# Transformer layers: windowed attention, routed experts, full attention, sine feed-forward

A Trainium2 kernel in Tile, and a series of changes to it. Each change is traced through the code, then its result is given.

The kernel runs windowed attention, a feed-forward layer of E = 8 experts, full attention and a sine feed-forward layer in turn. In `experts`, each of the first seven experts finds a threshold on its scores in NR = 11 rounds: VectorE counts in `count`, TensorE sums the counts into `tot`, and VectorE forms the next word `f`. Each round also advances the `serve` generators through `run_due`, which turn a selection into row indices and gather rows into `xe`, and the generator `values`, which multiplies the gathered rows by the expert's weights. In `experts`, every pool gives a tag a fixed number of slots, and while all of them are held a tile's first write waits until an earlier tile of its tag has been released by all its accesses. Under `with tc.manual_schedule():` each engine works through its instructions in the order in which these interleaved generators write them.

## The inputs

The reference program's inputs, by name, type and shape:

~~~text
L0_attn_x: float32 [16, 512, 128]
L0_attn_w_qkv: float32 [3072, 128]
L0_attn_w_out: float32 [128, 1024]
L0_ffn_centroids: float32 [8, 128]
L0_ffn_ln_g: float32 [128]
L0_ffn_ln_b: float32 [128]
L0_ffn_w1: float32 [8, 128, 512]
L0_ffn_b1: float32 [8, 512]
L0_ffn_w2: float32 [8, 512, 128]
L0_ffn_b2: float32 [8, 128]
L1_attn_Wqkv: float32 [128, 384]
L1_attn_bqkv: float32 [384]
L1_attn_Wout: float32 [128, 128]
L1_attn_bout: float32 [128]
L1_ffn_W1: float32 [128, 512]
L1_ffn_b1: float32 [512]
L1_ffn_quantum_phases: float32 [512]
L1_ffn_quantum_weights_real: float32 [512]
L1_ffn_quantum_weights_imag: float32 [512]
L1_ffn_W2: float32 [512, 128]
L1_ffn_b2: float32 [128]
~~~

## The kernel

This version passes the check below. Parts that the changes do not touch are left out, as marked.

~~~python
import math
from contextlib import ExitStack
import numpy as np
import concourse.bass as bass
import concourse.tile as tile
from concourse import mybir
from concourse._compat import with_exitstack
from concourse.masks import make_identity
F32 = mybir.dt.float32
I32 = mybir.dt.int32
F32R = mybir.dt.float32r
BF16 = mybir.dt.bfloat16
AF = mybir.ActivationFunctionType
ALU = mybir.AluOpType
AX = mybir.AxisListType
PSUM = bass.MemoryType.PSUM
AFTER = mybir.DependencyInfo(mybir.DependencyClass.Sync, mybir.DependencyReason.DATA)
DRAM = bass.MemoryType.DRAM
P = 128
B, T, C = 16, 512, 128
NTB = T // P
NT = B * NTB
LN_EPS = 1e-5
RMS_EPS = 1e-6
H0, D0, WIN = 16, 64, 32
QT = 64
KW = QT + WIN
NEG = -1e30
E, FF = 8, 512
CAP = B * T // E
FC = FF // P
SHIFTS = list(range(29, 1, -3)) + [0]
NR = len(SHIFTS)
NCAND = 8
HR = 32
FAR = 3.4028234663852886e38
H1, D1 = 16, 8
NG, NJ, PADH = 4, 4, 32
SCALE1 = D1 ** -0.5
TWO_PI = 2.0 * math.pi
INV_2PI = 1.0 / TWO_PI
ROUND = 12582912.0
PI_A = 6.28125
PI_B = TWO_PI - PI_A
PI_IN = 3.1415925
TURN = 6.283185
def constants():
    t = np.arange(T, dtype=np.float32)
    def angles(d):
        inv = (1.0 / np.float32(10000.0) ** (np.arange(0, d, 2, dtype=np.float32) / np.float32(d))).astype(np.float32)
        return np.outer(t, inv).astype(np.float32).T
    a = angles(D0)
    rope0 = np.tile(np.stack([np.cos(a), np.sin(a)], 1), (4, 1, 1))
    a = angles(D1)
    rope1 = np.stack([np.cos(a), np.sin(a)], 1)
    rope1 = np.tile(np.repeat(rope1, H1 // 4, 0), (8, 1, 1))
    q, k = np.arange(QT)[:, None], np.arange(KW)[None, :]
    inside = (k >= q) & (k <= q + WIN)
    mask = np.stack([inside & (k + QT * i >= WIN) for i in range(T // QT)], 1)
    mask = np.where(mask, 0.0, NEG).reshape(QT, NTB, 2, KW).transpose(0, 2, 1, 3)
    mask = np.concatenate([mask, mask])
    i = np.arange(P)
    tri = i[:, None] < i[None, :]
    c, g = i // B, i % B
    u = (c.astype(np.uint32) << SHIFTS[0]).astype(np.uint32)
    first = np.where(c == 0, 0, np.where(u >> 31, u ^ np.uint32(1 << 31), ~u))
    steps = [first] + [np.where(c < 4, c, 0) << x if x == 0 else c << x for x in SHIFTS[1:]]
    steps = np.stack(steps, 1).astype(np.uint32).view(np.int32)
    cc = np.arange(NCAND)
    weight = np.stack([np.where((cc > 0) & ((cc < 4) | (x > 0)), 2.0 ** x, 0.0) for x in SHIFTS])
    weight = np.tile(weight.reshape(1, -1), (P, 1))
    pick = c[:, None] == cc[None, :]
    same = c[:, None] == c[None, :]
    lower = same & (g[:, None] < g[None, :])
    hr = np.tile(np.arange(HR)[None, :], (P, 1))
    slot = i[:, None] + P * cc[None, :]
    route = np.concatenate([weight, pick, same, lower, tri, hr, hr + 1, slot, i[:, None]], 1)
    f = np.float32
    return {
        "c_rope0": rope0.astype(f), "c_rope1": rope1.astype(f), "c_mask": mask.astype(f),
        "c_steps": steps, "c_route": route.astype(f),
    }
class Net:
    def __init__(self, ctx, tc, a):
        self.tc, self.nc, self.a = tc, tc.nc, a
        self.keep = ctx.enter_context(tc.tile_pool(name="keep", bufs=1))
        self.small = ctx.enter_context(tc.tile_pool(name="small", bufs=3))
    def const(self, shape, name, dtype=F32):
        return self.keep.tile(shape, dtype, name=name, tag=name)
def per_token(ap, n=P):
    return ap.unsqueeze(2).to_broadcast([ap.shape[0], ap.shape[1], n])
def stats(net, x4, name):
    nc, k = net.nc, x4.shape[1]
    st = net.small.tile([P, k, 6], F32, name=f"st_{name}", tag="st")
    mv = net.small.tile([P, k, 2], F32, name=f"mv_{name}", tag="mv")
    for j in range(k):
        nc.vector.bn_stats(st[:, j, :], x4[:, j, :])
        nc.vector.bn_aggr(mv[:, j, :], st[:, j, :])
    return mv
def coeffs(net, mv, mul, add, name, r=None, nm=None):
    nc, k = net.nc, mv.shape[1]
    v = net.small.tile([P, k], F32, name=f"v_{name}", tag="cv")
    if r is None:
        r = net.small.tile([P, k], F32, name=f"r_{name}", tag="cr")
        nm = net.small.tile([P, k], F32, name=f"nm_{name}", tag="cnm")
    nc.vector.tensor_scalar(v, mv[:, :, 1], mul, add, op0=ALU.mult, op1=ALU.add)
    nc.gpsimd.tensor_tensor(r, v, net.mhalf[:, 0:1].to_broadcast([P, k]), ALU.pow)
    nc.vector.scalar_tensor_tensor(nm, mv[:, :, 0], -1.0, r, op0=ALU.mult, op1=ALU.mult)
    return r, nm
def scaled(net, out4, x4, r, nm):
    for j in range(x4.shape[1]):
        net.nc.vector.tensor_scalar(
            out4[:, j, :], x4[:, j, :], r[:, j : j + 1], nm[:, j : j + 1], op0=ALU.mult, op1=ALU.add
        )
def normed(net, pool, x4, name, mul=1.0, add=LN_EPS):
    r, nm = coeffs(net, stats(net, x4, name), mul, add, name)
    z = pool.tile([P, x4.shape[1], C], F32, name=f"z_{name}", tag="z")
    scaled(net, z, x4, r, nm)
    return z
def add_normed(net, pool, x4, o4, name):
    z = normed(net, pool, o4, name)
    net.nc.gpsimd.tensor_tensor(x4, x4, z, ALU.add)
def normed_in(net, x4, name, out, scale=None, mul=1.0, add=LN_EPS):
    nc, k = net.nc, x4.shape[1]
    st = net.small.tile([P, k, 6], F32, name=f"st_{name}", tag="st")
    mv = net.small.tile([P, k, 2], F32, name=f"mv_{name}", tag="mv")
# ... lines 127 to 131 left out
    v = net.small.tile([P, k], F32, name=f"v_{name}", tag="cv")
    nc.vector.tensor_scalar(v, mv[:, :, 1], mul, add, op0=ALU.mult, op1=ALU.add)
    r = net.small.tile([P, k], F32, name=f"r_{name}", tag="cr")
    nc.gpsimd.tensor_tensor(r, v, net.mhalf[:, 0:1].to_broadcast([P, k]), ALU.pow)
    yield 2
    nm = net.small.tile([P, k], F32, name=f"nm_{name}", tag="cnm")
    nc.vector.scalar_tensor_tensor(nm, mv[:, :, 0], -1.0, r, op0=ALU.mult, op1=ALU.mult)
    for j in range(k):
        if scale:
            scale(out[:, j, :], x4[:, j, :], r[:, j : j + 1], nm[:, j : j + 1])
        else:
            nc.gpsimd.tensor_scalar(
                out[:, j, :], x4[:, j, :], r[:, j : j + 1], nm[:, j : j + 1], op0=ALU.mult, op1=ALU.add
            )
def run_due(tasks, now):
    for task in list(tasks):
        if task[0] <= now:
            lag = next(task[1], None)
            if lag is None:
                tasks.remove(task)
            else:
                task[0] = now + lag
def transposed(net, psum, z4, name, tag):
    ps = psum.tile([P, T], F32, name=f"tp_{name}", tag=tag)
    for j in range(z4.shape[1]):
        net.nc.tensor.transpose(ps[:, j * P : (j + 1) * P], z4[:, j, :], net.ident)
    return ps
def setup(net):
# ... lines 160 to 195 left out
    with net.tc.tile_pool(name="ps_setup", bufs=1, space=PSUM) as ps:
        pt = ps.tile([P, P], F32, name="pt_cols")
        nc.tensor.transpose(pt, rows, net.ident)
        nc.vector.tensor_copy(net.cols, pt)
    def col(key):
        i, n = net.col_at[key]
        return net.cols[:, i : i + n]
    net.col = col
def windowed_attention(net):
    nc, tc, a = net.nc, net.tc, net.a
    NU, NP, NC = 2 * B, H0 // 4, H0 * D0 // P
    HALF = D0 // 2
    with ExitStack() as ctx:
        wp = ctx.enter_context(tc.tile_pool(name="w0", bufs=1))
        rope = wp.tile([P, 2, T], F32, name="rope0")
        nc.scalar.dma_start(out=rope, in_=a["c_rope0"])
        mask = wp.tile([P, 2, NTB, KW], BF16, name="mask0")
        eye = wp.tile([P, P], BF16, name="eye0")
        nc.vector.tensor_copy(eye, net.ident)
        wqk = wp.tile([P, 2, NG, 2, P], F32, name="wqk")
        wv = wp.tile([P, H0 * D0], F32, name="wv")
        wo = wp.tile([P, NC, C], F32, name="wo0")
        with tc.tile_pool(name="wload", bufs=1) as lp, tc.tile_pool(name="ps_w", bufs=2, space=PSUM) as ps:
            raw_m = lp.tile([P, 2, NTB, KW], F32, name="raw_m")
            nc.scalar.dma_start(out=raw_m, in_=a["c_mask"])
            nc.vector.tensor_copy(mask, raw_m)
            raw = lp.tile([P, 2 * NG, 2, C], F32, name="raw_qk")
# ... lines 223 to 227 left out
            raw_v = lp.tile([P, NC, C], F32, name="raw_v")
            nc.sync.dma_start(out=raw_v, in_=w[2 * H0 * D0 :, :].rearrange("(n p) c -> p n c", p=P))
            raw_o = lp.tile([P, H0 * D0], F32, name="raw_o")
            nc.scalar.dma_start(out=raw_o, in_=a["L0_attn_w_out"])
            for g in range(NG):
                pt = ps.tile([P, 2, 2, P], F32, name=f"pw_{g}", tag="pw")
# ... lines 234 to 237 left out
            for g in range(NC // 4):
                pt = ps.tile([P, 4, P], F32, name=f"pwv_{g}", tag="pw")
# ... lines 240 to 242 left out
            for g in range(NC // 4):
                pt = ps.tile([P, 4, P], F32, name=f"pwo_{g}", tag="pw")
# ... lines 245 to 249 left out
        qT = [wp.tile([P, NP, T], F32, name=f"qT{i}") for i in range(2)]
        kT = [wp.tile([P, NP, WIN + T], F32, name=f"kT{i}") for i in range(2)]
        v_odd = [wp.tile([P, NTB, T], F32, name=f"v_odd{i}") for i in range(2)]
        v_even = [wp.tile([P, NTB, T], F32, name=f"v_even{i}") for i in range(2)]
# ... lines 254 to 256 left out
        tok = ctx.enter_context(tc.tile_pool(name="tok0", bufs=2))
        rp = ctx.enter_context(tc.tile_pool(name="turn0", bufs=2))
        up = ctx.enter_context(tc.tile_pool(name="unit0", bufs=2))
        sp = ctx.enter_context(tc.tile_pool(name="s0", bufs=3))
        dp = ctx.enter_context(tc.tile_pool(name="far0", bufs=3, space=DRAM))
        ps_s = ctx.enter_context(tc.tile_pool(name="ps0_s", bufs=1, space=PSUM))
        ps_q = ctx.enter_context(tc.tile_pool(name="ps0_q", bufs=1, space=PSUM))
        ps_x = ctx.enter_context(tc.tile_pool(name="ps0_x", bufs=3, space=PSUM))
        ps_o = ctx.enter_context(tc.tile_pool(name="ps0_o", bufs=1, space=PSUM))
        xnT, ao, oT, pairs, tasks = {}, {}, {}, {}, []
        def by_scalar(out, x, r, nm):
            nc.scalar.activation(out, x, AF.Identity, bias=nm, scale=r)
        def prepare(b):
            z = tok.tile([P, NTB, C], F32, name=f"z_a{b}", tag="z")
            yield from normed_in(net, net.x[b], f"a{b}", z, by_scalar, 1.0 + RMS_EPS, LN_EPS * RMS_EPS)
            yield 2
            pz = transposed(net, ps_x, z, f"a{b}", "x")
            x = tok.tile([P, T + WIN], F32, name=f"xnT_{b}", tag="xnT")
            nc.scalar.copy(x[:, :T], pz)
            nc.scalar.copy(x[:, T:], pz[:, :WIN])
            xnT[b] = x
        def project(u, kind, g):
            b, half = divmod(u, 2)
            n = f"{u}_{kind}_{g}"
            ps = ps_q.tile([P, 2, T], F32, name=f"pq_{n}", tag="q")
# ... lines 282 to 285 left out
            t1 = rp.tile([P, 2, T], F32, name=f"t1_{n}", tag="t1")
            nc.vector.tensor_tensor(t1, ps, rope[:, 0:1, :].to_broadcast([P, 2, T]), ALU.mult)
            t2 = rp.tile([P, 2, T], F32, name=f"t2_{n}", tag="t2")
            nc.vector.tensor_tensor(t2, ps, rope[:, 1:2, :].to_broadcast([P, 2, T]), ALU.mult)
            far = dp.tile([2, 2, 2, HALF, T], F32, name=f"far_{n}", tag="far")
# ... lines 291 to 299 left out
        def values(u, j):
            b, half = divmod(u, 2)
            pv = ps_x.tile([P, T], F32, name=f"pv_{u}_{j}", tag="x")
# ... lines 303 to 312 left out
        def score(n):
            u, p = divmod(n, NP)
            q, k = qT[u % 2], kT[u % 2]
            s = ps_s.tile([P, 2, T], F32, name=f"s_{n}", tag="s")
# ... lines 317 to 332 left out
            nmax = sp.tile([P, 2, NTB], F32, name=f"nmax_{n}", tag="nmax")
# ... lines 334 to 336 left out
            pr = sp.tile([P, 2, NTB, KW], F32, name=f"pr_{n}", tag="pr")
# ... lines 338 to 343 left out
        def weigh(n):
            pr = pairs[n].rearrange("p r j k -> p (r j) k")
            sums = sp.tile([P, 2 * NTB], F32, name=f"sums_{n}", tag="sums")
            nc.vector.tensor_reduce(sums, pr, AX.X, ALU.add)
            rc = sp.tile([P, 2 * NTB], F32, name=f"rc_{n}", tag="rc")
            nc.vector.reciprocal(rc, sums)
            nc.gpsimd.tensor_tensor(pr, pr, per_token(rc, KW), ALU.mult)
        def turn(n):
            pr = pairs[n]
            prT = sp.tile([P, 2, 2, NTB, QT], F32, name=f"prT_{n}", tag="prT")
            pt = [ps_x.tile([P, 2, NTB, QT], F32, name=f"pt_{n}_{c}", tag="x") for c in range(2)]
            for r in range(2):
                for j in range(NTB):
                    for c in range(2):
                        at = slice(QT * c, QT * c + QT)
                        nc.tensor.transpose(pt[c][:KW, r, j, :], pr[at, r, j, :], net.ident[at, at])
            for c in range(2):
                nc.scalar.copy(prT[:KW, c], pt[c][:KW])
            pairs[n] = prT
        def products(n):
            u, p = divmod(n, NP)
            prT = pairs.pop(n)
            if p == 0:
                oT[u] = up.tile([P, NP, T], F32, name=f"oT_{u}", tag="oT")
            po = ps_o.tile([P, T], F32, name=f"po_{n}", tag="o")
# ... lines 369 to 379 left out
        def project_out(u, part):
            b, half = divmod(u, 2)
            pf = ps_x.tile([P, 2, C], F32, name=f"pf_{u}_{part}", tag="x")
# ... lines 383 to 390 left out
            if half == 0 and part == 0:
                ao[b] = tok.tile([P, NTB, C], F32, name=f"ao_{b}", tag="ao")
# ... lines 393 to 397 left out
        def close(b):
# ... lines 399 to 408 left out
            z = tok.tile([P, NTB, C], F32, name=f"z_e{b}", tag="z")
# ... lines 410 to 414 left out
            nT = tok.tile([P, T], F32, name=f"nT_{b}", tag="nT")
# ... lines 416 to 419 left out
            pe = ps_x.tile([E, T], F32, name=f"pe_{b}", tag="x")
            nc.tensor.matmul(pe, lhsT=net.col("L0_ffn_centroids"), rhs=nT, start=True, stop=True)
            sc = tok.tile([E, T], F32, name=f"sc_{b}", tag="sc")
            nc.vector.tensor_copy(sc, pe)
            nc.sync.dma_start(out=net.scores[:, b, :], in_=sc)
        with tc.manual_schedule():
            for _ in prepare(0):
                pass
            for n in range(-NP - 2, NP * (NU + 2) + 16):
# ... lines 429 to 434 left out
                if ahead < NU:
                    kind, g = ((1, 0), (0, 0), (1, 1), (0, 1))[k]
                    task = project(ahead, kind, g)
                    tasks.append([n + next(task), task])
                if 0 <= u + 1 < NU and p >= 2:
                    values(u + 1, p - 1)
# ... lines 441 to 456 left out
def experts(net):
    nc, tc, a = net.nc, net.tc, net.a
    HT = CAP // 2
    NS = CAP // P
    with ExitStack() as ctx:
        kp = ctx.enter_context(tc.tile_pool(name="route", bufs=1))
        fp = ctx.enter_context(tc.tile_pool(name="field", bufs=1))
        dp = ctx.enter_context(tc.tile_pool(name="field2", bufs=2))
        op = ctx.enter_context(tc.tile_pool(name="own", bufs=2))
        rp = ctx.enter_context(tc.tile_pool(name="round", bufs=2))
        wp = ctx.enter_context(tc.tile_pool(name="ew", bufs=2))
        xp = ctx.enter_context(tc.tile_pool(name="ex", bufs=2))
        ep = ctx.enter_context(tc.tile_pool(name="ee", bufs=1))
        ps_c = ctx.enter_context(tc.tile_pool(name="ps_c", bufs=2, space=PSUM))
        ps_r = ctx.enter_context(tc.tile_pool(name="ps_r", bufs=1, space=PSUM))
        ps_i = ctx.enter_context(tc.tile_pool(name="ps_i", bufs=1, space=PSUM))
        ps_t = ctx.enter_context(tc.tile_pool(name="ps_et", bufs=1, space=PSUM))
        ps_h = ctx.enter_context(tc.tile_pool(name="ps_eh", bufs=2, space=PSUM))
        ps_o = ctx.enter_context(tc.tile_pool(name="ps_eo", bufs=1, space=PSUM))
        with tc.manual_schedule():
            steps = kp.tile([P, NR], I32, name="steps")
            nc.scalar.dma_start(out=steps, in_=a["c_steps"])
            widths = [NR * NCAND, NCAND, P, P, P, HR, HR, NS, 1]
            route = kp.tile([P, sum(widths)], F32, name="route_c")
            nc.scalar.dma_start(out=route, in_=a["c_route"])
            at = np.cumsum([0] + widths)
            weight, pick, same, lower, tri, hr0, hr1, slot_no, row_no = (
                route[:, at[i] : at[i + 1]] for i in range(len(widths))
            )
            owns = {}
            def load_own(e):
                owns[e] = op.tile([P, T], F32, name=f"own_{e}", tag="own")
                nc.scalar.dma_start(
                    out=owns[e],
                    in_=net.scores[e].rearrange("(o b) t -> o b t", o=1).to_broadcast([NCAND, B, T]),
                )
            load_own(0)
            load_own(1)
            ones = fp.tile([P, T], F32, name="ones_row")
            nc.vector.memset(ones, 1.0)
            gone = fp.tile([P, T], F32, name="gone")
            nc.vector.memset(gone, 0.0)
            slots = kp.tile([P, NT], F32, name="slots_f")
            nc.vector.memset(slots, 0.0)
            b1 = net.col("L0_ffn_b1")
            weights = {}
            def load_weights(e):
                w1 = wp.tile([P, FF], F32, name=f"w1_{e}", tag="w1")
                nc.sync.dma_start(out=w1, in_=a["L0_ffn_w1"][e])
                w2 = wp.tile([P, FC, C], F32, name=f"w2_{e}", tag="w2")
                nc.sync.dma_start(out=w2, in_=a["L0_ffn_w2"][e].rearrange("(f p) d -> p f d", p=P))
                b2 = wp.tile([P, 1, C], F32, name=f"b2_{e}", tag="b2")
                nc.sync.dma_start(out=b2[:, 0, :], in_=a["L0_ffn_b2"][e : e + 1, :].to_broadcast([P, C]))
                weights[e] = w1, w2, b2
            def serve(e, take):
                yield 1
                pt = ps_r.tile([P, NTB, B], F32, name=f"pt_{e}", tag="r")
                for q in range(NTB):
                    nc.tensor.transpose(pt[:, q, :], take[:B, q * P : (q + 1) * P], net.ident[:B, :B])
                tk = rp.tile([P, NT], F32, name=f"tk_{e}", tag="tk")
                nc.scalar.copy(tk.rearrange("p (g q) -> p q g", q=NTB), pt)
                yield 1
                pc = ps_r.tile([P, 2, NT], F32, name=f"pc_{e}", tag="r")
                nc.tensor.matmul(pc[:, 0, :], lhsT=tri, rhs=tk, start=True, stop=True)
                nc.tensor.matmul(pc[:, 1, :], lhsT=net.ones, rhs=tk, start=True, stop=True)
                upto = rp.tile([P, NT], F32, name=f"upto_{e}", tag="upto")
                yield 1
                nc.vector.tensor_tensor_scan(upto, ones[:, :NT], pc[:, 1, :], 0.0, op0=ALU.mult, op1=ALU.add)
                rank = rp.tile([P, NT], F32, name=f"rank_{e}", tag="rank")
                nc.vector.tensor_tensor(rank, upto, pc[:, 1, :], ALU.subtract)
# ... lines 527 to 530 left out
                hi = rp.tile([P, NT], F32, name=f"hi_{e}", tag="hi")
                nc.vector.tensor_scalar(
                    hi, rank, 1.0 / HR, -1.0 / HR - 0.5 * (HR - 1) / HR, op0=ALU.mult, op1=ALU.add
                )
                nc.vector.tensor_scalar(hi, hi, ROUND, -ROUND, op0=ALU.add, op1=ALU.add)
                lo = rp.tile([P, NT], F32, name=f"lo_{e}", tag="lo")
                nc.vector.scalar_tensor_tensor(lo, hi, -float(HR), rank, op0=ALU.mult, op1=ALU.add)
                is_lo = dp.tile([P, NT, HR], BF16, name=f"is_lo_{e}", tag="is_lo")
                nc.gpsimd.tensor_tensor(
                    is_lo, per_token(lo, HR), hr1.unsqueeze(1).to_broadcast([P, NT, HR]), ALU.subtract
                )
                nc.scalar.activation(is_lo, is_lo, AF.Square)
                nc.scalar.activation(is_lo, is_lo, AF.Relu, bias=1.0, scale=-1.0)
                is_hi = dp.tile([P, NT, HR], BF16, name=f"is_hi_{e}", tag="is_hi")
                part = NT // 4
                for i in range(4):
                    n = slice(part * i, part * (i + 1))
                    yield 1
                    nc.vector.tensor_tensor(
                        is_hi[:, n, :], per_token(hi[:, n], HR),
                        hr0.unsqueeze(1).to_broadcast([P, part, HR]), ALU.is_equal
                    )
                    nc.scalar.activation(is_hi[:, n, :], is_hi[:, n, :], AF.Copy, scale=row_no)
                yield 1
                before = fp.tile([P, NS, NT], BF16, name=f"before_{e}", tag="before")
                nc.vector.tensor_tensor(
                    before, upto.unsqueeze(1).to_broadcast([P, NS, NT]), per_token(slot_no, NT), ALU.is_le
                )
                yield 1
                nn = rp.tile([P, NS], F32, name=f"nn_{e}", tag="nn")
                nc.vector.tensor_reduce(nn, before, AX.X, ALU.add)
                nc.vector.scalar_tensor_tensor(tk, tk, float(e * CAP - 1), rank, op0=ALU.mult, op1=ALU.add)
                pi = ps_i.tile([P, NS], F32, name=f"pi_{e}", tag="i")
                for i in range(NT // 8):
                    for n in range(8 * i, 8 * i + 8):
                        for k in range(NTB):
                            nc.tensor.matmul(
                                pi[HR * k : HR * (k + 1), :], lhsT=is_lo[:, n, :], rhs=is_hi[:, n, k::NTB],
                                start=(n == 0), stop=(n == NT - 1),
                            )
                    if i == 0:
                        nc.gpsimd.tensor_tensor(slots, slots, tk, ALU.add)
                    yield 1
                idx = kp.tile([P, NS], I32, name=f"idx_{e}", tag=f"idx_{e}")
                nc.vector.scalar_tensor_tensor(idx, nn, float(P), pi, op0=ALU.mult, op1=ALU.add)
                while done[0] < e - 1:
                    yield 1
                xe = xp.tile([P, NS, C], F32, name=f"xe_{e}", tag="xe")
                for i in range(NS):
                    nc.gpsimd.indirect_dma_start(
                        out=xe[:, i, :], out_offset=None, in_=net.seen,
                        in_offset=bass.IndirectOffsetOnAxis(ap=idx[:, i : i + 1], axis=0),
                    )
                    if i % 2:
                        yield 1
                yield 3
                fetched.append((e, xe))
            fetched, done = [], [0]
            def values():
                pieces = 0
                def piece(*args, **kw):
                    nonlocal pieces
                    nc.tensor.matmul(*args, **kw)
                    pieces += 1
                    return pieces % 3 == 0
                for e in range(E):
                    while not fetched:
                        yield
                    which, xe = fetched.pop(0)
                    assert which == e
                    w1, w2, b2 = weights[e]
                    for h in range(2):
                        u = f"{e}_{h}"
                        pz = transposed(net, ps_t, xe[:, 4 * h : 4 * h + 4, :], f"x{u}", "t")
                        xT = ep.tile([P, HT], F32, name=f"xT_{u}", tag="xT")
# ... lines 606 to 609 left out
                        hT = ep.tile([P, FC, HT], F32, name=f"hT_{u}", tag="hT")
                        for f in range(FC):
                            ph = ps_h.tile([P, HT], F32, name=f"ph_{u}_{f}", tag="h")
# ... lines 613 to 621 left out
                        po = ps_o.tile([P, HT // P, C], F32, name=f"po_{u}", tag="o")
# ... lines 623 to 629 left out
                        ho = ep.tile([P, HT // P, C], F32, name=f"ho_{u}", tag="ho")
# ... lines 631 to 634 left out
                        )
                    done[0] += 1
                    if e + 2 < E:
                        load_weights(e + 2)
            load_weights(0)
            load_weights(1)
            tasks, now = [], 0
            worker = values()
            def count(score, f, name):
                hit = dp.tile([P, T], BF16, name=f"hit_{name}", tag="hit")
                cnt = rp.tile([P, 1], F32, name=f"cnt_{name}", tag="cnt")
                nc.vector.tensor_scalar(hit, score, f.bitcast(F32), None, op0=ALU.is_ge, op1=ALU.add, accum_out=cnt)
                tot = ps_c.tile([P, NCAND], F32, name=f"tot_{name}", tag="tot")
                nc.tensor.matmul(tot, lhsT=cnt.to_broadcast([P, P]), rhs=pick, start=True, stop=True)
                return tot
            score = owns[0]
            for e in range(E - 1):
                f, cur = steps[:, 0:1], None
                pre = None
                for r in range(NR):
                    name = f"{e}_{r}"
                    tot = count(score, f, name)
                    if r:
                        new = rp.tile([P, 1], I32, name=f"cur_{name}", tag="cur")
                        nc.vector.tensor_tensor(new, cur, bits, ALU.bitwise_xor)
                        cur = new
                    if r == 0:
                        if e + 1 < E - 1:
                            pre = dp.tile([P, T], F32, name=f"pre_{e}", tag="pre")
                            if e:
                                nc.gpsimd.tensor_tensor(pre, owns.pop(e + 1), gone, ALU.add)
                            else:
                                nc.scalar.copy(pre, owns.pop(1))
                    run_due(tasks, now)
                    next(worker)
                    next(worker)
                    now += 1
                    enough = rp.tile([P, NCAND], F32, name=f"enough_{name}", tag="enough")
                    got = rp.tile([P, 1], F32, name=f"got_{name}", tag="got")
# ... lines 674 to 677 left out
                    bits = rp.tile([P, 1], I32, name=f"bits_{name}", tag="bits")
                    if r == 0:
                        nc.vector.tensor_scalar(bits, got, -2.0 ** 31, None, op0=ALU.add)
                        flip = rp.tile([P, 1], I32, name=f"flip_{name}", tag="flip")
# ... lines 682 to 684 left out
                        cur = flip
                    else:
                        nc.vector.tensor_scalar(bits, got, 1.0, None, op0=ALU.mult)
                    f = rp.tile([P, 1], I32, name=f"f_{name}", tag="f")
                    if r + 1 < NR:
                        nc.vector.tensor_scalar(
                            f, steps[:, r + 1 : r + 2], bits, cur, op0=ALU.bitwise_xor, op1=ALU.bitwise_xor
                        )
                    else:
                        nc.vector.tensor_tensor(f, cur, bits, ALU.bitwise_xor)
                th = f.bitcast(F32)
                n2 = rp.tile([P, 2], F32, name=f"n2_{e}", tag="n2")
                above = fp.tile([P, T], F32, name=f"above_{e}", tag="above")
                nc.vector.tensor_scalar(above, score, th, None, op0=ALU.is_gt, op1=ALU.add, accum_out=n2[:, 0:1])
                equal = fp.tile([P, T], F32, name=f"equal_{e}", tag="equal")
                nc.vector.tensor_scalar(equal, score, th, None, op0=ALU.is_equal, op1=ALU.add, accum_out=n2[:, 1:2])
                pn = ps_c.tile([P, 1], F32, name=f"pn_{e}", tag="tot")
                nc.tensor.matmul(pn, lhsT=same, rhs=n2[:, 0:1], start=True, stop=False)
                nc.tensor.matmul(pn, lhsT=lower, rhs=n2[:, 1:2], start=False, stop=True)
                upto = fp.tile([P, T], F32, name=f"upto_eq{e}", tag="upto_eq")
                nc.vector.tensor_tensor_scan(upto, ones, equal, 0.0, op0=ALU.mult, op1=ALU.add)
                if pre is not None:
                    nc.vector.scalar_tensor_tensor(pre, above, -FAR, pre, op0=ALU.mult, op1=ALU.add)
                open_ = rp.tile([P, 1], F32, name=f"open_{e}", tag="open")
                nc.vector.tensor_scalar(open_, pn, -1.0, float(CAP), op0=ALU.mult, op1=ALU.add)
                nc.vector.scalar_tensor_tensor(equal, upto, open_, equal, op0=ALU.is_le, op1=ALU.mult)
                if pre is not None:
                    nc.vector.scalar_tensor_tensor(pre, equal, -FAR, pre, op0=ALU.mult, op1=ALU.add)
                    score = pre
                nc.gpsimd.tensor_tensor(above, above, equal, ALU.add)
                take = fp.tile([P, T], F32, name=f"take_{e}", tag="take")
                nc.scalar.activation(take, above, AF.Copy, scale=-FAR)
                nc.gpsimd.tensor_tensor(gone, gone, take, ALU.add)
                tasks.append([now, serve(e, above)])
                if e + 2 < E - 1:
                    load_own(e + 2)
            rest = fp.tile([P, T], F32, name="rest", tag="equal")
            nc.vector.tensor_scalar(rest, gone, 0.0, None, op0=ALU.is_equal)
            tasks.append([now + NR, serve(E - 1, rest)])
            going = True
            while tasks or going:
                run_due(tasks, now)
                for _ in range(2):
                    going = next(worker, "done") is None
                now += 1
            nc.vector.tensor_copy(net.slots, slots)
def full_attention(net):
    nc, tc, a = net.nc, net.tc, net.a
    HS, HQ, HD = H1 // 2, H1 // 4, D1 // 2
    KR = 6 * D1
    with ExitStack() as ctx:
        wp = ctx.enter_context(tc.tile_pool(name="w1", bufs=1))
        raw = wp.tile([P, 3, H1, D1], F32, name="raw1")
        nc.sync.dma_start(out=raw, in_=a["L1_attn_Wqkv"].rearrange("c (s h d) -> c s h d", s=3, h=H1))
        rope = wp.tile([P, 2, T], F32, name="rope1")
        nc.scalar.dma_start(out=rope, in_=a["c_rope1"])
        w = wp.tile([P, 2, 2, 2, 2, HD, HQ], F32, name="wqk1")
# ... lines 742 to 747 left out
        bias = wp.tile([P, 2], F32, name="bias1")
# ... lines 749 to 758 left out
        vbias = wp.tile([P, 1, H1 * D1], F32, name="vbias")
# ... lines 760 to 762 left out
        wo = wp.tile([P, C], F32, name="wo1")
        nc.sync.dma_start(out=wo, in_=a["L1_attn_Wout"])
        bout = wp.tile([P, 1, C], F32, name="bout")
        nc.sync.dma_start(
            out=bout[:, 0, :], in_=a["L1_attn_bout"].rearrange("(o c) -> o c", o=1).to_broadcast([P, C])
        )
        ones_row = net.ones[: H1, :]
        qs = [wp.tile([P, HQ, T], F32R, name=f"qs{i}") for i in range(5)]
        ks = [wp.tile([P, HQ, T], F32R, name=f"ks{i}") for i in range(5)]
# ... lines 772 to 780 left out
        VW = D1 + 2
        vs = [wp.tile([P, NTB, VW * H1 + PADH - VW], F32, name=f"vs{i}") for i in range(3)]
        for i in range(3):
            nc.gpsimd.memset(vs[i], 1.0)
        dp = ctx.enter_context(tc.tile_pool(name="far1", bufs=2, space=DRAM))
        tok = ctx.enter_context(tc.tile_pool(name="tok1", bufs=2))
        rp = ctx.enter_context(tc.tile_pool(name="rope1p", bufs=1))
        op = ctx.enter_context(tc.tile_pool(name="out1", bufs=1))
        up = ctx.enter_context(tc.tile_pool(name="unit1", bufs=2))
        ep = ctx.enter_context(tc.tile_pool(name="e1", bufs=12))
        ps_s = ctx.enter_context(tc.tile_pool(name="ps1_s", bufs=2, space=PSUM))
        ps_e = ctx.enter_context(tc.tile_pool(name="ps1_e", bufs=3, space=PSUM))
        ps_o = ctx.enter_context(tc.tile_pool(name="ps1_o", bufs=1, space=PSUM))
        def two_banks(name):
            return ps_s.tile([P, 2, T], F32, name=name, tag="s")
        def halves(hi, x):
            nc.vector.tensor_scalar(hi.bitcast(I32), x.bitcast(I32), -4096, None, op0=ALU.bitwise_and)
        def arrive(b):
            xb = net.x[b]
            hb = tok.tile([P, NTB, C], F32, name=f"hb_{b}", tag="fo")
# ... lines 801 to 806 left out
            y = tok.tile([P, NTB, C], F32, name=f"y_{b}", tag="z")
# ... lines 808 to 817 left out
        def project(b):
            z = tok.tile([P, NTB, C], F32, name=f"z_f{b}", tag="z")
# ... lines 820 to 824 left out
            zT = tok.tile([P, T], F32, name=f"zT_{b}", tag="zT")
# ... lines 826 to 834 left out
            for half in range(2):
                t = rp.tile([P, T], F32, name=f"qk_{b}_{half}", tag=f"side{half}")
# ... lines 837 to 851 left out
            away = dp.tile([2, 2, 2, 2, 2, HD * HQ, T], F32, name=f"away_{b}", tag="away")
            cuts = []
            for half in range(3):
                if half < 2:
                    t1 = rp.tile([P, T], F32, name=f"t1_{b}_{half}", tag=f"t1{half}")
                    nc.gpsimd.tensor_tensor(t1, side[half], rope[:, 0, :], ALU.mult)
                    t2 = rp.tile([P, T], F32, name=f"t2_{b}_{half}", tag="t2")
# ... lines 859 to 869 left out
                if half < 2:
                    yield 3
                    cut = rp.tile([P, 2, T], F32, name=f"cut_{b}_{half}", tag=f"cut{half}")
# ... lines 873 to 886 left out
        def score(b, k):
            z, s, i = k // (HQ * NTB), k // NTB % HQ, k % NTB
            q, kk = qs[(2 * b + z) % 5], ks[(2 * b + z) % 5]
            if s == 0 and i == 0:
                nms[b, z] = up.tile([P, 2, HQ, NTB], F32, name=f"nm_{b}_{z}", tag="nm")
            ps = two_banks(f"s1_{b}_{k}")
            for r in range(2):
                rows = slice(64 * r, 64 * r + KR)
                nc.tensor.matmul(
                    ps[:, r, :], lhsT=q[rows, s, i * P : (i + 1) * P], rhs=kk[rows, s, :], start=True, stop=True
                )
            nc.vector.tensor_reduce(nms[b, z][:, :, s, i], ps, AX.X, ALU.max, negate=True)
        def greatest(b, z):
# ... lines 900 to 904 left out
            hi = rp.tile([P, P], F32, name=f"hi_m{b}_{z}", tag="hi_m")
            halves(hi[:n], pm[:n, :P])
            lo = rp.tile([P, P], F32, name=f"lo_m{b}_{z}", tag="lo_m")
# ... lines 908 to 915 left out
        def attend(b, k):
# ... lines 917 to 920 left out
            for r in range(2):
                rows = slice(64 * r, 64 * r + KR + 2)
                t = ps_e.tile([P, T], F32, name=f"sT1_{b}_{k}_{r}", tag="st")
# ... lines 924 to 927 left out
            for r in range(2):
                e = ep.tile([P, T], F32, name=f"ex_{b}_{k}_{r}", tag="ex")
                nc.scalar.activation(e, st[r], AF.Exp, scale=SCALE1)
                weights.append(e)
        def products(b, k):
            g, i = divmod(k, NTB)
            if i == 0:
                outs.append(ps_o.tile([P, T], F32, name=f"po1_{b}_{g}", tag="o"))
            for j in range(NJ):
                nc.tensor.matmul(
                    outs[-1][PADH * j : PADH * (j + 1), :], lhsT=vs[b % 3][:, i, VW * (NJ * g + j) : VW * (NJ * g + j) + PADH], rhs=weights.pop(0),
                    start=(i == 0), stop=(i == NTB - 1),
                )
        def put_away(b, g):
            if g == 0:
                heaps[b] = dp.tile([NG, P, T], F32, name=f"heap_{b}", tag="heap")
            ou = up.tile([P, T], F32, name=f"ou_{b}_{g}", tag="ou")
            nc.scalar.copy(ou, outs.pop())
            nc.sync.dma_start(out=heaps[b][g], in_=ou)
        def output(b):
            yield 2
            heap = heaps.pop(b).rearrange("g (j r) t -> (g j) r t", r=PADH)
            sc = op.tile([P, T * H1 // P], F32, name=f"sc_{b}", tag="sc")
            nc.sync.dma_start(out=sc, in_=heap[:, D1, :].rearrange("h (q t) -> h q t", q=D1))
            oc = op.tile([P, T], F32, name=f"oc_{b}", tag="oc")
            nc.sync.dma_start(out=oc, in_=heap[:, :D1, :])
            yield 4
            rc = op.tile([P, T * H1 // P], F32, name=f"rc_{b}", tag="rc")
            nc.vector.reciprocal(rc, sc)
            rb = op.tile([P, T], F32, name=f"rb_{b}", tag="rb")
            far = dp.tile([H1, 1, T], F32, name=f"far_{b}", tag="far")
# ... lines 959 to 961 left out
            oT = op.tile([P, T], F32, name=f"oT1_{b}", tag="oT")
# ... lines 963 to 967 left out
            o = tok.tile([P, NTB, C], F32, name=f"fo_{b}", tag="fo")
# ... lines 969 to 973 left out
        BEATS = 2 * NG * NTB
# ... lines 975 to 997 left out
def sine_ffn(net, out):
    nc, tc, a = net.nc, net.tc, net.a
    with ExitStack() as ctx:
        wp = ctx.enter_context(tc.tile_pool(name="w2", bufs=1))
        w1 = wp.tile([P, FF], F32, name="w1f")
        nc.sync.dma_start(out=w1, in_=a["L1_ffn_W1"])
        w2 = wp.tile([P, FC, C], F32, name="w2f")
        nc.sync.dma_start(out=w2, in_=a["L1_ffn_W2"].rearrange("(f p) d -> p f d", p=P))
        b2 = wp.tile([P, C], F32, name="b2f")
# ... lines 1007 to 1009 left out
        def column(name):
            return wp.tile([P, FC], F32, name=name)
        def turned(x, name):
            k = column(f"k_{name}")
            nc.vector.tensor_scalar(k, x, INV_2PI, ROUND, op0=ALU.mult, op1=ALU.add)
            nc.vector.tensor_scalar(k, k, -ROUND, None, op0=ALU.add)
            r = column(f"r_{name}")
            nc.vector.scalar_tensor_tensor(r, k, -PI_A, x, op0=ALU.mult, op1=ALU.add)
            nc.vector.scalar_tensor_tensor(r, k, -PI_B, r, op0=ALU.mult, op1=ALU.add)
            nc.vector.tensor_scalar(r, r, PI_IN, -PI_IN, op0=ALU.min, op1=ALU.max)
            return r
# ... lines 1021 to 1035 left out
        tok = ctx.enter_context(tc.tile_pool(name="tok2", bufs=3))
        hp = ctx.enter_context(tc.tile_pool(name="hidden2", bufs=2))
        up = ctx.enter_context(tc.tile_pool(name="unit2", bufs=5))
        ps_t = ctx.enter_context(tc.tile_pool(name="ps2_t", bufs=1, space=PSUM))
        ps_h = ctx.enter_context(tc.tile_pool(name="ps2_h", bufs=5, space=PSUM))
        ps_o = ctx.enter_context(tc.tile_pool(name="ps2_o", bufs=2, space=PSUM))
        def by_scalar(out, x, r, nm):
            nc.scalar.activation(out, x, AF.Identity, bias=nm, scale=r)
        zTs, hTs = {}, {}
        def enter(b):
            z = tok.tile([P, NTB, C], F32, name=f"z_g{b}", tag="z")
            yield from normed_in(net, net.x[b], f"g{b}", z, by_scalar)
            yield 1
            pz = transposed(net, ps_t, z, f"g{b}", "t")
            zTs[b] = tok.tile([P, T], F32, name=f"zT2_{b}", tag="zT")
            nc.scalar.copy(zTs[b], pz)
        def hidden(b, f):
            u = f"{b}_{f}"
            if f == 0:
                hTs[b] = hp.tile([P, FC, T], F32, name=f"hT2_{b}", tag="hT")
            ph = ps_h.tile([P, T], F32, name=f"ph2_{u}", tag="h")
            nc.tensor.matmul(ph, lhsT=w1[:, f * P : (f + 1) * P], rhs=zTs[b], start=True, stop=True)
            turns = up.tile([P, T], F32, name=f"turns_{u}", tag="turns")
            nc.scalar.activation(turns, ph, AF.Identity, bias=base[:, f : f + 1], scale=0.1 * INV_2PI)
            yield 1
            whole = up.tile([P, T], F32, name=f"whole_{u}", tag="whole")
# ... lines 1062 to 1069 left out
        def leave(b):
            xb, hT = net.x[b], hTs[b]
            po = ps_o.tile([P, NTB, C], F32, name=f"po2_{b}", tag="o")
# ... lines 1073 to 1079 left out
            o = tok.tile([P, NTB, C], F32, name=f"go_{b}", tag="go")
# ... lines 1081 to 1098 left out
def sandwich(ctx: ExitStack, tc: tile.TileContext, a: dict, out: bass.AP):
    net = Net(ctx, tc, a)
    setup(net)
    far = ctx.enter_context(tc.tile_pool(name="dram", bufs=1, space=DRAM))
    net.seen = far.tile([B * T, C], F32, name="seen")
    net.scores = far.tile([E, B, T], F32, name="scores")
    net.back = far.tile([B * T, C], F32, name="back")
# ... lines 1106 to 1112 left out
def kernel(**inputs):
# ... lines 1114 to 1117 left out
    for name, x in {**inputs, **constants()}.items():
        x = np.ascontiguousarray(x)
        arrays[f"in_{name}_dram"] = x
        a[name] = nc.dram_tensor(f"in_{name}_dram", x.shape, mybir.dt.from_np(x.dtype), kind="ExternalInput").ap()
    out = nc.dram_tensor("out_dram", (B, T, C), F32, kind="ExternalOutput").ap()
# ... lines 1123 to 1127 left out
~~~

## The check

Each version is built for the chip and then run in the instruction-level simulator with its race detector on. The run must end, and the outputs must be finite and agree with the reference within bounds. A version can fail by a data race (a PSUM bank conflict among them), a semaphore race, a deadlock, NaN or inf, wrong values, a read of memory that it has not written, or a refusal by the build. The simulator fills memory that was never written with NaN and refuses most reads of bytes that still belong to an earlier tile. Tile gives a tile its slot at its first write; tiles of one tag take their slots in the order in which the code first writes them, while other ready work may be reordered; a deadlock over slots is found when the kernel is built.

## Change 1, to the kernel above

~~~diff
--- before.py
+++ after.py
@@ -541,7 +541,7 @@
                 )
                 nc.scalar.activation(is_lo, is_lo, AF.Square)
                 nc.scalar.activation(is_lo, is_lo, AF.Relu, bias=1.0, scale=-1.0)
-                is_hi = dp.tile([P, NT, HR], BF16, name=f"is_hi_{e}", tag="is_hi")
+                is_hi = fp.tile([P, NT, HR], BF16, name=f"is_hi_{e}", tag="is_hi")
                 part = NT // 4
                 for i in range(4):
                     n = slice(part * i, part * (i + 1))
@@ -571,10 +571,8 @@
                     if i == 0:
                         nc.gpsimd.tensor_tensor(slots, slots, tk, ALU.add)
                     yield 1
-                idx = kp.tile([P, NS], I32, name=f"idx_{e}", tag=f"idx_{e}")
+                idx = rp.tile([P, NS], I32, name=f"idx_{e}", tag="idx")
                 nc.vector.scalar_tensor_tensor(idx, nn, float(P), pi, op0=ALU.mult, op1=ALU.add)
-                while done[0] < e - 1:
-                    yield 1
                 xe = xp.tile([P, NS, C], F32, name=f"xe_{e}", tag="xe")
                 for i in range(NS):
                     nc.gpsimd.indirect_dma_start(
~~~

The change gives `is_hi` one slot in `fp`, puts `idx` under one tag of `rp`, and removes the wait on `done` before the gather into `xe`. Two things are to be checked: whether the matmuls that read one expert's `is_hi` are all written before the next `serve` first writes it, and whether `values` has written its last read of an `xe` slot before `serve` refills it.

`serve(0)` first writes `is_hi` on VectorE in part 0 of the `ALU.is_equal` loop. Three yields lead to part 3, one to `before`, one to `nn` and matmul trip i = 0, and seven to trip i = 7: 12 rounds. `serve(1)` is queued NR = 11 rounds later and runs the same lines, so its part 0 comes one round before trip 7. In that round `run_due` takes `serve(0)` first, for trip 6, then `serve(1)`. Trip 7, 32 matmuls that read `is_hi_0`, is not yet written.

VectorE, a strict FIFO, stops at the write of `is_hi_1`, whose only slot `is_hi_0` holds. The next round opens with `count`: its `tensor_scalar` into `cnt` stands behind that write, and the matmul into `tot` needs `cnt`. Matmuls start in program order, and trip 7 is written after `tot`. So `is_hi_1` waits for trip 7, trip 7 for `tot`, `tot` for `cnt`, and `cnt` for `is_hi_1`: a deadlock.

`xe` and `idx` have two slots each, so their first refill is in `serve(2)`, which lies beyond this circle.

Verdict: it deadlocks.

Result: the version deadlocked.

~~~text
DeadlockException: Deadlock detected!
Tile is_hi_1_15058 (needed by I-15105, InstTensorTensor from kernel.py::549) is waiting for a slot of tag 'is_hi' of pool 'field' (bufs=1); all of that tag's slots are held by is_hi_0_14648.
If the tiles on a line above must be live at the same time, raise bufs= for their tag or give some of them another tag.
  line 1121, in kernel: with tile.TileContext(nc) as tc:
~~~

## Change 2, to the kernel above

~~~diff
--- before.py
+++ after.py
@@ -493,11 +493,11 @@
             load_own(0)
             load_own(1)
             ones = fp.tile([P, T], F32, name="ones_row")
-            nc.vector.memset(ones, 1.0)
+            nc.gpsimd.memset(ones, 1.0)
             gone = fp.tile([P, T], F32, name="gone")
-            nc.vector.memset(gone, 0.0)
+            nc.gpsimd.memset(gone, 0.0)
             slots = kp.tile([P, NT], F32, name="slots_f")
-            nc.vector.memset(slots, 0.0)
+            nc.gpsimd.memset(slots, 0.0)
             b1 = net.col("L0_ffn_b1")
             weights = {}
             def load_weights(e):
@@ -552,7 +552,7 @@
                     )
                     nc.scalar.activation(is_hi[:, n, :], is_hi[:, n, :], AF.Copy, scale=row_no)
                 yield 1
-                before = fp.tile([P, NS, NT], BF16, name=f"before_{e}", tag="before")
+                before = dp.tile([P, NS, NT], BF16, name=f"before_{e}", tag="before")
                 nc.vector.tensor_tensor(
                     before, upto.unsqueeze(1).to_broadcast([P, NS, NT]), per_token(slot_no, NT), ALU.is_le
                 )
@@ -661,12 +661,8 @@
                     if r == 0:
                         if e + 1 < E - 1:
                             pre = dp.tile([P, T], F32, name=f"pre_{e}", tag="pre")
-                            if e:
-                                nc.gpsimd.tensor_tensor(pre, owns.pop(e + 1), gone, ALU.add)
-                            else:
-                                nc.scalar.copy(pre, owns.pop(1))
+                            nc.gpsimd.tensor_tensor(pre, owns.pop(e + 1), gone, ALU.add)
                     run_due(tasks, now)
-                    next(worker)
                     next(worker)
                     now += 1
                     enough = rp.tile([P, NCAND], F32, name=f"enough_{name}", tag="enough")
~~~

The change moves three memsets to GpSimd, gives `before` two slots, forms every `pre` by adding `gone`, and advances `worker` once per round instead of twice. Two things are to be checked: whether `gone` still holds only zeros when the first `pre` is formed, and whether at the slower pace each `xe` slot's last read is written before `serve` refills it.

GpSimd writes `gone` with `nc.gpsimd.memset(gone, 0.0)`. At e = 0, r = 0 it reads `gone` for the first `pre`. The addition `nc.gpsimd.tensor_tensor(gone, gone, take, ALU.add)` follows only after 11 rounds. The tracked dependencies on `gone` keep memset, read and rewrite in this order, and each Q7 core handles the same 16 partitions in all three. The first `pre` is therefore `own_1` plus zero.

`xp` has two slots, so `xe` of expert e takes the slot of expert e - 2. In `values` the transposes of both halves precede `done[0] += 1`. `serve(e)` stays in `while done[0] < e - 1` until e - 1 experts, numbered 0 to e - 2, are finished, so the reads of that slot are written before the gather, at any pace. One worker step per round can lengthen that wait but cannot end it early. A waiting `serve` has already read `pi` and `nn`, and its `idx` has a tag of its own. The last loop advances `tasks` and `worker` until both end, so each wait ends. `before`, with two slots, is reduced one round after its write.

Verdict: it passes the check.

Result: the version passed the check.

## Change 3, on top of change 2

~~~diff
--- before.py
+++ after.py
@@ -552,7 +552,7 @@
                     )
                     nc.scalar.activation(is_hi[:, n, :], is_hi[:, n, :], AF.Copy, scale=row_no)
                 yield 1
-                before = dp.tile([P, NS, NT], BF16, name=f"before_{e}", tag="before")
+                before = fp.tile([P, NS, NT], BF16, name=f"before_{e}", tag="before")
                 nc.vector.tensor_tensor(
                     before, upto.unsqueeze(1).to_broadcast([P, NS, NT]), per_token(slot_no, NT), ALU.is_le
                 )
~~~

The change takes `before` from `fp`, with one slot per tag, instead of `dp`, with two. Two things are to be checked: whether the `tensor_reduce` into `nn` that reads one expert's `before` is written ahead of the next expert's first write of it, and whether `serve(E - 1, rest)`, queued at `now + NR`, keeps that same order with the `serve` in front of it.

`before` is written on VectorE by the `ALU.is_le` instruction, and a single `yield 1` separates it from `nc.vector.tensor_reduce(nn, before, AX.X, ALU.add)`, also on VectorE. The read is thus written one round after the write. The next `serve` is queued NR = 11 rounds later and runs the same lines, so its first write of `before` comes 10 rounds after that reduce. The wait `while done[0] < e - 1` stands behind both instructions and cannot stretch the gap. When VectorE reaches the next write, the reduce that frees the slot of 8 x 64 x 2 = 1,024 bytes lies ahead of it in the same strict FIFO, so no circle can form over this slot.

The seven searches take 77 rounds, so `serve(6)` is queued at `now` = 77 and `serve(E - 1, rest)` at 77 + 11 = 88. The final loop calls `run_due(tasks, now)` once per trip and adds 1 to `now`, the same pace as the rounds. The last pair is again 11 rounds apart, and the reduce of `serve(6)` is written 10 rounds before `serve(7)` needs the slot.

Verdict: it passes the check.

Result: the version passed the check.
